# Transformer block: differential cross-attention, top-p expert mixture, gated cross-attention, quantised feed-forward

A Trainium2 kernel in raw Bass, and a series of changes to it. Each change is traced through the code, then its result is given.

Each engine runs one hand-written instruction stream, and every dependency between streams is a named semaphore that one side increments and the other awaits by count. The sync queue loads inputs and the expert weights into the two slots of `raw`; the tensor engine does all products and transposes into the eight banks of `ps`; the scalar and vector engines evacuate those banks, and Pool computes inverse roots and the low halves of the split weights. A first attention phase feeds a router and a loop of 64 tiles (two halves of the rows, eight experts, four column tiles each), in which `up` results are rectified, split into `hhi` and `hlo`, multiplied down and accumulated into `acc`. Before and between tiles, the units of `PREP` prepare the second attention through banks 6, 7, 0, 1 and 3, with `prep_ready`, `pevac_a` and `pevac_d` counting products and evacuations. A gated second attention and a quantised feed-forward follow.

## The inputs

The reference program's inputs, by name, type and shape:

~~~text
x: float32 [2, 512, 128]
ctx_1024: float32 [2, 77, 128]
mask_BxS2_bk0: bool [2, 77]
g_xattn: float32 [2]
g_ffn: float32 [2]
L0_xattn_Wq: float32 [128, 128]
L0_xattn_Wk: float32 [64, 128]
L0_xattn_Wv: float32 [128, 128]
L0_xattn_Wo: float32 [128, 128]
L0_xattn_lambda_q1: float32 [64]
L0_xattn_lambda_k1: float32 [64]
L0_xattn_lambda_q2: float32 [64]
L0_xattn_lambda_k2: float32 [64]
L0_ffn_Wr: float32 [128, 8]
L0_ffn_br: float32 [8]
L0_ffn_W1: float32 [8, 128, 512]
L0_ffn_b1: float32 [8, 512]
L0_ffn_W2: float32 [8, 512, 128]
L0_ffn_b2: float32 [8, 128]
L1_xattn_Wq: float32 [128, 1024]
L1_xattn_Wkv: float32 [128, 2048]
L1_xattn_Wo: float32 [1024, 128]
L1_xattn_bo: float32 [128]
L1_ffn_clip_x: float32 [1]
L1_ffn_clip_down: float32 [1]
L1_ffn_w_gate: float32 [352, 128]
L1_ffn_w_up: float32 [352, 128]
L1_ffn_w_down: float32 [128, 352]
~~~

## The kernel

This version passes the check below. Parts that the changes do not touch are left out, as marked.

~~~python
import math
from contextlib import ExitStack
import concourse.bass as bass
from concourse import mybir
F32 = mybir.dt.float32
F32R = mybir.dt.float32r
BF16 = mybir.dt.bfloat16
U8 = mybir.dt.uint8
ALU = mybir.AluOpType
ACT = mybir.ActivationFunctionType
AX = mybir.AxisListType.X
P = 128
B, N, D = 2, 512, 128
S = 77
T = B * N
NTILE = T // P
HD = D // 2
E, F = 8, 512
FT = F // P
H1, DH = 16, 64
INNER = H1 * DH
NI = INNER // P
HS = H1 * S
NB = -(-HS // P)
I = 352
IT = 3
ILAST = I - 2 * P
LAMBDA_INIT = 0.8 - 0.6 * math.exp(-0.3 * 12)
EPS = 1e-5
TOP_P = 0.8
QMAX = 127.0
MAGIC = 1.5 * 2.0 ** 23
NEG = -3.4028234663852886e38
CH_T0 = [0, 2, 4, 6]
BATCH = [0, 1, 0, 0, 0, 1, 1, 1]
CAUSAL = S - N + 1
assert (N // P - 1) * P - 1 + CAUSAL <= 0, "rows before the last tile see no context token"
HT = T // 2
HTILE = HT // P
HG = [(0, 6), (6, 6), (12, 4)]
G3 = [(0, 3), (3, 3), (6, 2)]
EARLY = dict(ctxT=B * S, wkT2=2 * HD, wvT=D, woT=D, wq=D)
LATE = dict(b1T=E * FT, b2T=E, wr=E, gsc=6, br=E, bo=D, lam=4 * HD)
def ranges(widths):
    at, found = 0, {}
    for name, w in widths.items():
        found[name] = (at, at + w)
        at += w
    return found, at
def build(nc, x, early, late, mask, l1w_in, ffnw_in, experts, out):
    st = ExitStack()
    with st:
        def sb(name, shape, dt=F32):
            return st.enter_context(nc.sbuf_tensor(name, shape, dt))
        def sem(name):
            return st.enter_context(nc.semaphore(name))
        ps = st.enter_context(nc.psum_tensor("ps", [P, 8, 512], F32))
        gates_dram = nc.dram_tensor("gates_dram", (E, T), F32).ap()
        b1_dram = nc.dram_tensor("b1_dram", (E * FT, P), F32).ap()
# ... lines 60 to 66 left out
        def of(t, at, name):
            return t[:, at[name][0]:at[name][1]]
        ctxT, wkT2, wvT, woT, wq0_sb = (of(early_sb, early_at, n) for n in EARLY)
        b1T, b2T, wr_in, gsc, br_bc, bo_bc, lam_flat = (of(late_sb, late_at, n) for n in LATE)
# ... lines 71 to 88 left out
        VV = sb("VV", [S, B, 2, D])
# ... lines 90 to 107 left out
        G = sb("G", [P, 3, HT])
        wr0 = sb("wr0", [P, E])
        wr_sb = sb("wr_sb", [P, E])
        b1rows = sb("b1rows", [E * FT, P])
        raw = sb("raw", [P, 2, F + FT * D])
        w1r = sb("w1r", [P, 2, F])
# ... lines 114 to 125 left out
        WF = 2 * IT * D + I
# ... lines 127 to 133 left out
        VO = kvo[:].rearrange("p (b j d) -> p b j d", b=B, j=NB)
        hqb = kvo[:, 0:IT * T // 2].bitcast(BF16).rearrange("p (i t) -> p i t", i=IT)
        A1 = sb("A1", [P, B, H1, S])
        VOT = sb("VOT", [P, B, H1 * S])
# ... lines 138 to 140 left out
        SC = sb("SC", [P, B, H1, S])
        PR = sb("PR", [P, B, H1 * S])
        PTB = [A1[:].rearrange("p b h s -> p (b h s)")[:, 0:NB * P].rearrange("p (j d) -> p j d", d=P),
# ... lines 144 to 173 left out
        names = """x_loaded0 x_loaded1 x_loaded2 early_loaded late_loaded mask_loaded l1wa_loaded l1wb_loaded
            ffnw_loaded pool_const mask_ready dve_step pool_step
            xnb_ready b1_loaded2 lam_summed tanh_ready lam_exp tgli_ready kv0_ready kv0_evac v0_ready v0_evac vv_ready a0_ready a0_evac vv_evac
            ve_ready rstd_ready xn_ready xt_ready xt_evac xt_evac_d sc0_ready nmx0_ready exp0_ready w_ready wt_ready wt_evac
            pv_ready sq_ready rms_ready wt_evac_d x1_ready x2t_ready xhi_ready xlo_ready xt2_evac
            logit_ready lgsub_ready lgexp_ready gate_ready gt_ready gt_evac gt_stored
            prep_ready pevac_a pevac_d usum_ready u_ready urow_evac row_added
            acct_ready x2_ready xb_ready vo_ready vo_evac
            wmx_ready wqf_ready wgu_ready wgu_evac wq_ready wq_evac sd_evac
            x1t_ready x1t_evac sc1_ready sc1_masked nmx1_ready exp1_ready pr_ready pt_ready pt_evac pv1_ready x3_ready
            xmx_ready xmxa_ready sxi_ready qf_a qf_d qt_ready q_ready gu_ready sl_ready h_ready hmx_ready hmxa_ready
            shi_ready hqf_ready hqf_ready_p hqb_ready dn_ready o_ready out_ready out_stored
            raw_loaded0 raw_loaded1 b1_loaded wr0_loaded b1t_ready b1_evac b1_stored g_loaded0 g_loaded1 g_loaded2
            w1_folded b1_placed whi_ready w1_split w2_split wr_ready up_done hi_ready lo_ready down_done y_mul y_done""".split()
        s = {n: sem(n) for n in names}
        TILES = 2 * E * FT
        LAG = 3
        UPB = [0, 1, 2]
        YB = [4, 5] * 8
        X2B = [5, 2, 3, 3]
        X2C = [0, 0, 0, 2 * P]
        PVB = [3, 4, 6, 7]
        GB = 3
        GTB = [7, 3]
        ACCB = [6, 0]
        SIDE = [6, 7]
        def adds(k):
            return k - k // E
        def same_bank(k):
            return max((j for j in range(k) if YB[j] == YB[k]), default=-1)
        def tile_of(n):
            return n // (E * FT), n // FT % E, n % FT
        PREP = ([("kT", a, n, 0, 6 + u % 2) for u, (a, n) in enumerate(G3)]
                + [("A", a, n, par, (6, 0, 6)[u] + par) for u, (a, n) in enumerate(G3) for par in range(2)]
                + [("vT", a, n, 0, 3) for a, n in G3]
                + [("VOT", a, n, par, SIDE[par]) for a, n in G3 for par in range(2)])
        N_A, N_VT, N_VOT = len(G3), 3 * len(G3), 4 * len(G3)
        def on_act(u):
            return u + 1 - N_A
        SCB = [7, 6, 3]
        VOU = [(b, j0, nj) for b in range(B) for j0, nj in ((0, 4), (4, 4), (8, 2))]
        GUB = 2
        XMB, HMB = 7, 0
        HQ_DVE, HQ_POOL = 0, 4
        def prep_copies(unit, copy):
            kind, n0, cnt, par, bank = unit
            if kind in ("kT", "vT"):
                dst = (kT1 if kind == "kT" else vT1)[:, n0:n0 + cnt, :]
                return copy(dst.rearrange("p i d -> p (i d)"), ps[:, bank, 0:cnt * B * S], 1.0)
            src = ps[:, bank, 0:cnt * B * S].rearrange("p (i b s) -> p i b s", b=B, s=S)
            dst = A1[:] if kind == "A" else VOT[:].rearrange("p b (h s) -> p b h s", s=S)
            dst = dst.rearrange("p b (i two) s -> p i two b s", two=2)[:, n0:n0 + cnt, par, :, :]
            return copy(dst, src, DH ** -0.5 if kind == "A" else 1.0)
        def part_of(n):
            return range(0, 4) if n == 0 else range(4, NB)
        block = st.enter_context(nc.Block())
        @block.sync
        def _(eng):
            xv = x.rearrange("b (t p) d -> p b t d", p=P)
            eng.dma_start(xs[:, 0:2, :], xv[:, :, 3, :]).then_inc(s["x_loaded0"], 16)
            eng.dma_start(early_sb[:], early).then_inc(s["early_loaded"], 16)
            eng.dma_start(xs[:, 2:4, :], xv[:, 0, 0:2, :]).then_inc(s["x_loaded1"], 16)
            eng.dma_start(late_sb[:], late).then_inc(s["late_loaded"], 16)
            def load_expert(e):
                if e >= 2:
                    eng.wait_ge(s["w1_split"], e - 1)
                    eng.wait_ge(s["w2_split"], e - 1)
                loaded = s[f"raw_loaded{e % 2}"]
                eng.dma_start(w1r[:, e % 2, :], experts[e, 0:1, 0:F].broadcast_to([P, F])).then_inc(loaded, 16)
                eng.dma_start(raw[:, e % 2, :], experts[e, :, :]).then_inc(loaded, 16)
            def load_gates(k):
                half, e = divmod(k, E)
                if k >= 3:
                    eng.wait_ge(s["y_mul"], k - 2)
                eng.dma_start(G[:, k % 3, :], gates_dram[e:e + 1, half * HT:(half + 1) * HT].broadcast_to([P, HT])).then_inc(
                    s[f"g_loaded{k % 3}"], 16)
            def store_gates(half):
                eng.wait_ge(s["gt_evac"], half + 1)
                eng.dma_start(gates_dram[:, half * HT:(half + 1) * HT], gateT[half]).then_inc(s["gt_stored"], 16)
                eng.wait_ge(s["gt_stored"], 16 * (half + 1))
            load_expert(0)
            b1_0 = late_at["b1T"][0]
            eng.dma_start(vot_row[:, 0:F].rearrange("a (f p) -> a f p", p=P),
                          late[:, b1_0:b1_0 + FT].rearrange("p (a f) -> a f p", a=1), allow_slow_non_contiguous=True).then_inc(
                              s["b1_loaded"], 16)
            eng.dma_start(l1w[:, 0:2 * INNER], l1w_in[:, 0:2 * INNER]).then_inc(s["l1wa_loaded"], 16)
            eng.dma_start(xs[:, 4:5, :], xv[:, 0, 2:3, :]).then_inc(s["x_loaded2"], 16)
            eng.dma_start(xs[:, 5:8, :], xv[:, 1, 0:3, :]).then_inc(s["x_loaded2"], 16)
            late_w0 = late_at["wr"][0]
            eng.dma_start(wr0[:], late[0:1, late_w0:late_w0 + E].broadcast_to([P, E])).then_inc(s["wr0_loaded"], 16)
            load_expert(1)
            eng.dma_start(mask_u8[:].rearrange("p b s -> p (b s)"), mask).then_inc(s["mask_loaded"], 16)
            eng.dma_start(l1w[:, 2 * INNER:], l1w_in[:, 2 * INNER:]).then_inc(s["l1wb_loaded"], 16)
            eng.wait_ge(s["b1_stored"], 16)
            for e0, n, row in B1[1:]:
                eng.dma_start(row[:, 0:n * F], b1_dram[FT * e0:FT * (e0 + n), :].rearrange("(a f) p -> a (f p)", a=1)).then_inc(
                    s["b1_loaded2"], 16)
            load_expert(2)
            eng.wait_ge(s["prep_ready"], N_VT)
            eng.dma_start(wf_raw, ffnw_in).then_inc(s["ffnw_loaded"], 16)
            load_expert(3)
            store_gates(0)
            for k in range(3):
                load_gates(k)
            load_expert(4)
            load_expert(5)
            load_gates(3)
            load_expert(6)
            load_gates(4)
            load_expert(7)
            for k in range(5, E):
                load_gates(k)
            store_gates(1)
            for k in range(E, 2 * E):
                load_gates(k)
            ov = out.rearrange("b (t p) d -> p b t d", p=P)
            eng.wait_ge(s["out_ready"], 1)
# ... lines 291 to 296 left out
        def _(eng):
            steps = [0]
            def step(ins):
                steps[0] += 1
                ins.then_inc(s["pool_step"], 1)
                eng.wait_ge(s["pool_step"], steps[0])
            def inv_root(n, t0, t1):
                eng.wait_ge(s["ve_ready"], n)
                eng.tensor_tensor(rstd[:, t0:t1], ve[:, t0:t1], mhalf[:, t0:t1], ALU.pow).then_inc(s["rstd_ready"], 1)
            def inv_rms(c):
                t0, t1 = CH_T0[c], CH_T0[c] + 2
                eng.wait_ge(s["sq_ready"], c + 1)
                step(eng.tensor_scalar(ms[:, t0:t1], ss[:, t0:t1], 1.0 / D, EPS, ALU.mult, ALU.add))
                eng.tensor_tensor(rms[:, t0:t1], ms[:, t0:t1], mhalf[:, t0:t1], ALU.pow).then_inc(s["rms_ready"], 1)
            def fold_rows(e):
                eng.wait_ge(s[f"raw_loaded{e % 2}"], 32 * (e // 2 + 1))
                w1 = raw[:, e % 2, 0:F]
                eng.tensor_tensor(w1, w1, w1r[:, e % 2, :], ALU.subtract).then_inc(s["w1_folded"], 1)
            def low1(e):
                eng.wait_ge(s["whi_ready"], 2 * e + 1)
                eng.tensor_tensor(w1lo[:, e, :], raw[:, e % 2, 0:F], w1hi[:, e, :].bitcast(F32), ALU.subtract).then_inc(
                    s["w1_split"], 1)
            def low2(e):
                eng.wait_ge(s["whi_ready"], 2 * e + 2)
                eng.tensor_tensor(w2lo[:, e, :], raw[:, e % 2, F:], w2hi[:, e, :].bitcast(F32), ALU.subtract).then_inc(
                    s["w2_split"], 1)
            step(eng.memset(mhalf[:], -0.5))
            step(eng.memset(ident[:], 0.0))
            eng.affine_select(out=ident[:], in_=ident[:], compare_op=ALU.not_equal, fill=1.0, base=0,
                              pattern=[[-1, P]], channel_multiplier=1).then_inc(s["pool_const"], 1)
            step(eng.memset(tie[:], -1e-37))
            eng.affine_select(out=tie[:], in_=tie[:], compare_op=ALU.is_ge, fill=0.0, base=0,
                              pattern=[[1, E], [-1, E]], channel_multiplier=0).then_inc(s["pool_const"], 1)
            inv_root(1, 0, 2)
            inv_root(2, 2, 4)
            fold_rows(0)
            inv_rms(0)
            inv_rms(1)
            inv_root(3, 0, 2)
            low1(0)
            inv_root(4, 2, 4)
            low2(0)
            fold_rows(1)
            low1(1)
            low2(1)
            inv_root(5, 4, 8)
            eng.wait_ge(s["mask_loaded"], 16)
            step(eng.tensor_scalar(maskadd[:], mask_u8[:], -1.0, -NEG, ALU.add, ALU.mult))
            eng.affine_select(out=maskadd[:], in_=maskadd[:], compare_op=ALU.is_ge, fill=NEG,
                              base=(N // P - 1) * P + CAUSAL - 1, pattern=[[0, B], [-1, S]],
                              channel_multiplier=1).then_inc(s["mask_ready"], 1)
            for e in range(2, E):
                fold_rows(e)
                if e == 6:
                    inv_rms(3)
                low1(e)
                if e == 6:
                    inv_root(6, 4, 6)
                low2(e)
                if e == 5:
                    inv_rms(2)
                if e == 6:
                    inv_root(7, 6, 8)
            eng.wait_ge(s["wmx_ready"], 1)
            for c in range(7):
                w = D if c < 6 else I
                last = eng.tensor_scalar(wqf[:, c * D:c * D + w], wf_raw[:, c * D:c * D + w], winv[:, c:c + 1],
                                         MAGIC, ALU.mult, ALU.add)
            last.then_inc(s["wqf_ready"], 1)
            inv_root(8, 0, 2)
            eng.wait_ge(s["urow_evac"], 1)
            step(eng.tensor_tensor(urow[:], urow[:], tbo[:].unsqueeze(1).broadcast_to([P, B, D]), ALU.add))
# ... lines 369 to 372 left out
            def add_y(k):
                eng.wait_ge(s["y_mul"], k + 1)
                eng.wait_ge(s["y_done"], adds(k - 1))
                eng.tensor_tensor(acc[:], acc[:], ytmp[:, k % 2, :], ALU.add).then_inc(s["y_done"], 1)
            add_y(E + 1)
            add_y(E + 2)
            inv_root(9, 2, 4)
            for k in range(E + 3, 2 * E - 2):
                add_y(k)
            inv_root(10, 0, 2)
            inv_root(11, 4, 6)
            inv_root(12, 6, 8)
            eng.wait_ge(s["shi_ready"], 1)
            half, it = divmod(HQ_POOL, IT)
# ... lines 387 to 389 left out
        def _(eng):
            def copy(dst, src, scale):
                return eng.activation(dst, src, ACT.Copy, scale=scale)
            def xt_evac(n, bank, t0, w):
                eng.wait_ge(s["xt_ready"], n)
                eng.activation(xT[:, t0:t0 + w], ps[:, bank, 0:w], ACT.Copy).then_inc(s["xt_evac"], 1)
            def exps(c):
                eng.wait_ge(s["nmx0_ready"], c + 1)
                for j in range(2):
                    for h in range(2):
                        i = 2 * (CH_T0[c] + j) + h
                        last = eng.activation(E0[:, CH_T0[c] + j, h, :], ps[:, PVB[c], (2 * j + h) * S:(2 * j + h + 1) * S],
                                              ACT.Exp, bias=nmx0[:, i:i + 1], accum_out=se0[:, i:i + 1])
                last.then_inc(s["exp0_ready"], 1)
            def wt_evac(c):
                bank = c if c < 2 else PVB[c]
                eng.wait_ge(s["wt_ready"], c + 1)
                t0 = CH_T0[c] % HTILE
                eng.activation(wT[:, t0:t0 + 2, :].rearrange("p t d -> p (t d)"), ps[0:S, bank, 0:2 * P], ACT.Copy).then_inc(
                    s["wt_evac"], 1)
            def squares(c):
                eng.wait_ge(s["pv_ready"], c + 1)
                for j in range(2):
                    t = CH_T0[c] + j
                    last = eng.activation(xn[:, t, :], ps[:, PVB[c], 2 * j * D:(2 * j + 1) * D], ACT.Square,
                                          accum_out=ss[:, t:t + 1])
                last.then_inc(s["sq_ready"], 1)
# ... lines 417 to 424 left out
            def high1(e):
                eng.wait_ge(s["b1_placed"], e + 1)
                eng.activation(w1hi[:, e, :], raw[:, e % 2, 0:F], ACT.Copy).then_inc(s["whi_ready"], 1)
            def high2(e):
                eng.activation(w2hi[:, e, :], raw[:, e % 2, F:], ACT.Copy).then_inc(s["whi_ready"], 1)
            def prep_evac(u):
                eng.wait_ge(s["prep_ready"], u + 1)
                prep_copies(PREP[u], copy).then_inc(s["pevac_a"], 1)
            def high_input(c):
                eng.wait_ge(s["x2t_ready"], c + 1)
                eng.activation(xhi[:, 256 * c:256 * (c + 1)], ps[:, X2B[c], X2C[c]:X2C[c] + 256], ACT.Copy).then_inc(s["xhi_ready"], 1)
            def input_copy(c):
                eng.wait_ge(s["xlo_ready"], c + 1)
                copy(xT[:, 256 * c:256 * (c + 1)], ps[:, X2B[c], X2C[c]:X2C[c] + 256], 1.0).then_inc(s["xt2_evac"], 1)
            def router_exp(half):
                eng.wait_ge(s["lgsub_ready"], half + 1)
                eng.activation(pr[:], lg[:], ACT.Exp).then_inc(s["lgexp_ready"], 1)
            def gates_evac(half):
                eng.wait_ge(s["gt_ready"], half + 1)
                eng.activation(gateT[half], ps[0:E, GTB[half], :], ACT.Copy).then_inc(s["gt_evac"], 1)
            def context_sum(b):
                eng.wait_ge(s["pevac_a"], on_act(len(PREP) - 1))
                if b == 1:
                    eng.wait_ge(s["usum_ready"], 1)
                eng.activation(scrap, VOT[:, b, :], ACT.Copy, scale=1.0 / S, accum_out=usum[:, b:b + 1]).then_inc(
                    s["usum_ready"], 1)
# ... lines 451 to 459 left out
            def row_evac():
                eng.wait_ge(s["u_ready"], 1)
                eng.activation(urow[:].rearrange("p b d -> p (b d)"), ps[:, SIDE[1], 0:B * P], ACT.Copy,
                               scale=gth[:, 1:2]).then_inc(s["urow_evac"], 1)
            def wgu_evac(n):
                eng.wait_ge(s["wgu_ready"], n + 1)
                eng.activation(wguT[:, n, :, :].rearrange("p t d -> p (t d)"), ps[:, SIDE[n], 0:IT * P], ACT.Copy,
                               bias=-MAGIC).then_inc(s["wgu_evac"], 1)
            def wd_evac():
                eng.wait_ge(s["wq_ready"], 1)
                eng.activation(wdT[:, 0:2, :].rearrange("p t d -> p (t d)"), ps[:, SIDE[0], 0:2 * P], ACT.Copy, bias=-MAGIC)
                eng.activation(wdT[0:ILAST, 2, :], ps[0:ILAST, SIDE[0], 2 * P:3 * P], ACT.Copy, bias=-MAGIC).then_inc(
                    s["wq_evac"], 1)
                eng.activation(sdg[:], ps[:, SIDE[0], 3 * P:4 * P], ACT.Copy, scale=gth[:, 3:4]).then_inc(s["sd_evac"], 1)
# ... lines 474 to 490 left out
            eng.activation(kv0T[:, 0, :], ps[:, 7, 0:B * S], ACT.Copy).then_inc(s["kv0_evac"], 1)
            xt_evac(1, 0, 0, 256)
            eng.wait_ge(s["a0_ready"], 1)
            eng.activation(A0[:].rearrange("p b h s -> p h b s"), ps[:, 6:8, 0:B * S].rearrange(
                "p h (b s) -> p h b s", b=B), ACT.Copy, scale=HD ** -0.5).then_inc(s["a0_evac"], 1)
            eng.wait_ge(s["v0_ready"], 1)
            eng.activation(kv0T[:, 1, :], ps[:, 2, 0:B * S], ACT.Copy).then_inc(s["v0_evac"], 1)
            eng.wait_ge(s["late_loaded"], 16)
            eng.activation(gth[:, 0:4], gsc[:, 0:4], ACT.Tanh)
            eng.activation(gth[:, 4:6], gsc[:, 4:6], ACT.Tanh, scale=0.5).then_inc(s["tanh_ready"], 1)
            eng.wait_ge(s["lam_summed"], 1)
            eng.activation(lam_e[:], lam_s[:], ACT.Exp).then_inc(s["lam_exp"], 1)
            exps(0)
            eng.wait_ge(s["b1t_ready"], 1)
            eng.activation(b1rows[:], ps[0:E * FT, 2, 2 * P:3 * P], ACT.Copy).then_inc(s["b1_evac"], 1)
            exps(1)
            vvp = ps[0:S, 5, :].rearrange("p (b a d) -> p b a d", b=B, a=2)
            eng.wait_ge(s["vv_ready"], 1)
            eng.activation(VV[:, :, 0, :], vvp[:, :, 0, :], ACT.Copy)
            eng.wait_ge(s["tgli_ready"], 1)
            eng.activation(VV[:, :, 1, :], vvp[:, :, 1, :], ACT.Copy, scale=tgli[0:S, :]).then_inc(s["vv_evac"], 1)
            place_b1(0)
            squares(0)
            wt_evac(1)
            high1(0)
            eng.wait_ge(s["b1_evac"], 1)
            eng.dma_start(b1_dram, b1rows[:]).then_inc(s["b1_stored"], 16)
            squares(1)
            high2(0)
            prep_evac(N_A)
            prep_evac(N_A + 1)
            high_input(0)
            prep_evac(N_A + 2)
            prep_evac(N_A + 3)
            high_input(1)
            input_copy(0)
            input_copy(1)
            for n in range(TILES):
                eng.wait_ge(s["up_done"], n + 1)
                if n >= 4:
                    eng.wait_ge(s["down_done"], n - 3)
                eng.activation(hhi[:, n % 4, :], ps[:, UPB[n % 3], :], ACT.Relu).then_inc(s["hi_ready"], 1)
                if n == 1:
                    router_exp(0)
                if n in (0, 5, 8, 11, 14, 17, 20):
                    place_b1(max((n + 1) // 3, 1))
                    high1(max((n + 1) // 3, 1))
                if n in (1, 6, 9, 12, 15, 18, 21):
                    high2(max(n // 3, 1))
                if n == 3:
                    prep_evac(N_A + 4)
                    prep_evac(N_A + 5)
                if n == 5:
                    xt_evac(2, 3, HT, HT)
                if n == 6:
                    gates_evac(0)
                if n in (8, 9):
                    exps(n - 6)
                if n in (10, 12, 14):
                    prep_evac(N_VT + (n - 10) // 2)
                if n in (13, 14):
                    wt_evac(n - 11)
                if n in (16, 17):
                    squares(n - 14)
                if n in (21, 23, 25):
                    for u in range(2):
                        prep_evac(N_VOT + n - 21 + u)
                if n in (24, 27):
                    high_input(2 + (n - 24) // 3)
                if n in (25, 28):
                    input_copy(2 + (n - 25) // 3)
                if n == 26:
                    context_sum(0)
                if n == 30:
                    router_exp(1)
                if n == 31:
                    context_sum(1)
                if n in (27, 28, 29, 30, 32, 33):
# ... lines 569 to 609 left out
        def _(eng):
            def tr(dst, src, n=P):
                return eng.transpose(dst, src, ident[0:n, 0:n])
            def mm(dst, lhsT, rhs, start=True, stop=True):
                return eng.matmul(dst, lhsT, rhs, start=start, stop=stop)
            def spread(dst, col):
                return mm(dst, col.broadcast_to([P, P]), ident[:])
            def first_transposes(ready, n, bank, t0, t1):
                eng.wait_ge(s[ready], n)
                for t in range(t0, t1):
                    last = tr(ps[:, bank, (t - t0) * P:(t - t0 + 1) * P], xn[:, t, :])
                last.then_inc(s["xt_ready"], 1)
            def scores(c):
                if c == 1:
                    eng.wait_ge(s["xt_evac_d"], 1)
                else:
                    eng.wait_ge(s["xt_evac"], 1 if c == 0 else 2)
                for j in range(2):
                    t = CH_T0[c] + j
# ... lines 629 to 631 left out
            def weights_transposed(c):
                bank = c if c < 2 else PVB[c]
                eng.wait_ge(s["w_ready"], c + 1)
                for j in range(2):
                    last = tr(ps[0:S, bank, j * P:(j + 1) * P], Wt[:, CH_T0[c] + j, :])
                last.then_inc(s["wt_ready"], 1)
# ... lines 638 to 647 left out
            def input_transposes(c):
                eng.wait_ge(s["xn_ready"], 3 + c)
                if c == 1:
                    eng.wait_ge(s["b1_evac"], 1)
                if c == 2:
                    eng.wait_ge(s["pevac_a"], on_act(N_VOT - 1))
                if c == 3:
                    eng.wait_ge(s["xt2_evac"], 3)
                for j in range(2):
                    last = tr(ps[:, X2B[c], X2C[c] + j * P:X2C[c] + (j + 1) * P], xn[:, CH_T0[c] + j, :])
                last.then_inc(s["x2t_ready"], 1)
            def product(u, m):
                kind, n0, cnt, par, bank = PREP[u]
                rows, i = slice(par * DH, (par + 1) * DH), n0 + m
                dst = ps[:, bank, m * B * S:(m + 1) * B * S]
                if kind in ("kT", "vT"):
                    o = (INNER if kind == "vT" else 0) + i * P
                    done = mm(dst, wkv1_sb[:, o:o + P], ctxT)
                elif kind == "A":
                    done = mm(dst, wq1T[rows, i, :], kT1[rows, i, :])
                else:
                    done = mm(dst, wo1_sb[rows, i, :], vT1[rows, i, :])
                if m == cnt - 1:
                    done.then_inc(s["prep_ready"], 1)
            def prep_keys(u):
                if u == 0:
                    eng.wait_ge(s["l1wa_loaded"], 16)
                if u == 2:
                    eng.wait_ge(s["pevac_d"], 1)
                for m in range(PREP[u][2]):
                    product(u, m)
            def prep_pair(u):
                if u < N_VT:
                    eng.wait_ge(s["pevac_d"], N_A)
                if u == N_A + 2:
                    eng.wait_ge(s["wt_evac"], 1)
                if u in (N_A + 4, N_VOT + 2, N_VOT + 4):
                    eng.wait_ge(s["pevac_a"], on_act(u - 1))
                if u == N_VOT:
                    eng.wait_ge(s["pevac_a"], on_act(u - 1))
                    eng.wait_ge(s["x1_ready"], 4)
                for m in range(PREP[u][2]):
                    product(u, m)
                    product(u + 1, m)
            def prep_values(u):
                if u == N_VT:
                    eng.wait_ge(s["l1wb_loaded"], 16)
                    eng.wait_ge(s["xt_evac"], 2)
                else:
                    eng.wait_ge(s["pevac_a"], on_act(u - 1))
                for m in range(PREP[u][2]):
                    product(u, m)
            def logits(half):
                eng.wait_ge(s["xt2_evac"], 2 * half + 2)
                eng.wait_ge(s["wr_ready"], 1)
                if half == 0:
                    eng.wait_ge(s["x1_ready"], 1)
                for j in range(HTILE):
                    t = half * HTILE + j
                    last = mm(ps[:, GB, j * E:(j + 1) * E], xT[:, t * P:(t + 1) * P], wr_sb[:])
                last.then_inc(s["logit_ready"], 1)
            def gates_transposed(half):
                eng.wait_ge(s["gate_ready"], half + 1)
                for j in range(HTILE):
                    last = tr(ps[0:E, GTB[half], j * P:(j + 1) * P], gate[:, half * HTILE + j, :])
                last.then_inc(s["gt_ready"], 1)
            def vo(v):
                b, j0, nj = VOU[v]
                eng.wait_ge(s["pevac_a"], on_act(len(PREP) - 1))
                if v >= 2:
                    eng.wait_ge(s["vo_evac"], v - 1)
                for m in range(nj):
                    w = min(P, HS - (j0 + m) * P)
                    last = tr(ps[0:w, SIDE[v % 2], m * P:(m + 1) * P], VOT[:, b, (j0 + m) * P:(j0 + m) * P + w])
                last.then_inc(s["vo_ready"], 1)
            def wgu_transposed(n):
                eng.wait_ge(s["wqf_ready"], 1)
                eng.wait_ge(s["vo_evac"], len(VOU) - 1 + n)
                for t in range(IT):
                    c = n * IT + t
                    last = tr(ps[:, SIDE[n], t * P:(t + 1) * P], wqf[:, c * D:(c + 1) * D])
                last.then_inc(s["wgu_ready"], 1)
            def wd_transposed():
                eng.wait_ge(s["wgu_evac"], 1)
                for t in range(IT):
                    w = P if t < 2 else ILAST
                    tr(ps[0:w, SIDE[0], t * P:(t + 1) * P], wqf[:, 6 * D + t * P:6 * D + t * P + w])
                spread(ps[:, SIDE[0], 3 * P:4 * P], wsc[:, 6:7]).then_inc(s["wq_ready"], 1)
            def context_rows():
                eng.wait_ge(s["usum_ready"], B)
                eng.wait_ge(s["wgu_evac"], 2)
                for b in range(B):
                    last = spread(ps[:, SIDE[1], b * P:(b + 1) * P], usum[:, b:b + 1])
                last.then_inc(s["u_ready"], 1)
# ... lines 742 to 761 left out
            def attend1(b, j0, j1):
                eng.wait_ge(s["pt_evac"], b + 1)
                for j in range(j0, j1):
                    w = min(P, HS - j * P)
                    last = mm(ps[:, SCB[2], (2 + b) * P:(3 + b) * P], PTB[b][0:w, j, :], VO[0:w, b, j, :], j == 0, j == NB - 1)
                if j1 == NB:
                    last.then_inc(s["pv1_ready"], 1)
            eng.wait_ge(s["early_loaded"], 16)
            mm(ps[:, 7, 0:B * S], wkT2, ctxT).then_inc(s["kv0_ready"], 1)
            eng.wait_ge(s["pool_const"], 1)
            first_transposes("xn_ready", 1, 0, 0, 2)
            eng.wait_ge(s["kv0_evac"], 1)
            for h in range(2):
# ... lines 775 to 778 left out
            scores(0)
            first_transposes("xn_ready", 2, 1, 2, 4)
            for b in range(B):
                mm(ps[0:S, 5, b * 256:b * 256 + P], ctxT[:, b * S:(b + 1) * S], wvT)
# ... lines 783 to 796 left out
            prep_keys(2)
            prep_pair(N_A)
            prep_pair(N_A + 2)
            input_transposes(0)
            input_transposes(1)
            def up(n):
# ... lines 803 to 807 left out
                if n == 0:
                    eng.wait_ge(s["pevac_a"], on_act(N_A + 3))
                if n == 2:
                    eng.wait_ge(s["xt2_evac"], 2)
# ... lines 812 to 835 left out
            for n in range(TILES):
# ... lines 837 to 841 left out
                if n == 2:
                    prep_pair(N_A + 4)
                if n == 4:
                    eng.wait_ge(s["lgsub_ready"], 1)
                    first_transposes("xnb_ready", 1, 3, HTILE, NTILE)
                if n == 5:
                    eng.wait_ge(s["pevac_a"], on_act(N_VT - 1))
                    gates_transposed(0)
                if n == 6:
                    eng.wait_ge(s["xt_evac"], 2)
                if n == 7:
                    eng.wait_ge(s["gt_evac"], 1)
                if n in (6, 7):
                    scores(n - 4)
# ... lines 856 to 875 left out
                if n == 37:
                    context_rows()
                    eng.wait_ge(s["y_done"], adds(E - 1))
                    eng.wait_ge(s["gt_evac"], 2)
                    for t in range(HTILE):
                        last = tr(ps[:, GB, t * P:(t + 1) * P], acc[:, t * P:(t + 1) * P])
                    last.then_inc(s["acct_ready"], 1)
                if n == 40:
                    eng.wait_ge(s["xn_ready"], 7)
                    eng.wait_ge(s["sd_evac"], 1)
                    for t in range(2):
# ... lines 887 to 945 left out
        def _(eng):
            steps = [0]
            def step(ins):
                steps[0] += 1
                ins.then_inc(s["dve_step"], 1)
                return steps[0]
            def after(n):
                eng.wait_ge(s["dve_step"], n)
# ... lines 954 to 961 left out
            def normalise(n, t0, t1):
                eng.wait_ge(s["rstd_ready"], n)
                for j in range(t0, t1):
                    last = eng.tensor_scalar(xn[:, j, :], xs[:, j, :], mv[:, j, 0:1], rstd[:, j:j + 1], ALU.subtract, ALU.mult)
                return last
            def normalise_input(c):
                t0 = CH_T0[c]
                eng.memset(xn[:, t0:t0 + 2, 0:1], 1.0)
                eng.wait_ge(s["rstd_ready"], 3 + c if c < 2 else 4 + c)
                for j in range(2):
                    t = t0 + j
                    last = eng.scalar_tensor_tensor(xn[:, t, 1:], xs[:, t, 1:], mv[:, t, 0:1],
                                                    rstd[:, t:t + 1].broadcast_to([P, D - 1]), ALU.subtract, ALU.mult)
                last.then_inc(s["xn_ready"], 1)
            def copy(dst, src, scale):
                if scale != 1.0:
                    return eng.tensor_scalar(dst, src, scale, None, ALU.mult)
                return eng.tensor_copy(dst, src)
            def prep_evac(u):
                eng.wait_ge(s["prep_ready"], u + 1)
                prep_copies(PREP[u], copy).then_inc(s["pevac_d"], 1)
            def row_max(c):
                eng.wait_ge(s["sc0_ready"], c + 1)
                eng.tensor_reduce(nmx0[:, 4 * c:4 * c + 4], ps[:, PVB[c], 0:4 * S].rearrange("p (h s) -> p h s", s=S), AX,
                                  ALU.max, negate=True).then_inc(s["nmx0_ready"], 1)
# ... lines 987 to 995 left out
            def residual1(c):
                eng.wait_ge(s["rms_ready"], c + 1)
                for j in range(2):
                    t = CH_T0[c] + j
                    last = eng.scalar_tensor_tensor(xs[:, t, :], ps[:, PVB[c], (2 * j + 1) * P:2 * (j + 1) * P], rms[:, t:t + 1],
                                                    xs[:, t, :], ALU.mult, ALU.add)
                last.then_inc(s["x1_ready"], 1)
            def stats1(c):
                eng.wait_ge(s["x1_ready"], c + 1)
                norm_stats(CH_T0[c], CH_T0[c] + 2)
            def low_input(c):
                t = slice(256 * c, 256 * (c + 1))
                eng.wait_ge(s["xhi_ready"], c + 1)
                eng.tensor_tensor(xlo[:, t], ps[:, X2B[c], X2C[c]:X2C[c] + 256], xhi[:, t].bitcast(F32), ALU.subtract).then_inc(
                    s["xlo_ready"], 1)
# ... lines 1011 to 1054 left out
            def add_y(k):
                eng.wait_ge(s["y_mul"], k + 1)
                if k >= 2:
                    eng.wait_ge(s["y_done"], adds(k - 1))
                eng.tensor_tensor(acc[:], acc[:], ytmp[:, k % 2, :], ALU.add).then_inc(s["y_done"], 1)
# ... lines 1060 to 1076 left out
            def residual3(b):
                eng.wait_ge(s["pv1_ready"], b + 1)
                eng.scalar_tensor_tensor(xs[:, b, :], ps[:, SCB[2], (2 + b) * P:(3 + b) * P], gth[:, 1:2], xs[:, b, :],
                                         ALU.mult, ALU.add).then_inc(s["x3_ready"], 1)
            eng.wait_ge(s["x_loaded0"], 16)
            norm_stats(0, 2)
            normalise(1, 0, 2).then_inc(s["xn_ready"], 1)
            eng.wait_ge(s["x_loaded1"], 16)
            norm_stats(2, 4)
            eng.wait_ge(s["late_loaded"], 16)
            after(step(eng.tensor_tensor(lam_pr[:], lam_in[:, 0:2, :], lam_in[:, 2:4, :], ALU.mult)))
            eng.tensor_reduce(lam_s[:], lam_pr[:], AX, ALU.add).then_inc(s["lam_summed"], 1)
            normalise(2, 2, 4).then_inc(s["xn_ready"], 1)
            eng.wait_ge(s["xt_ready"], 2)
            eng.tensor_copy(xT[:, 256:512], ps[:, 1, 0:256]).then_inc(s["xt_evac_d"], 1)
            row_max(0)
            eng.wait_ge(s["tanh_ready"], 1)
            eng.tensor_scalar(tgli[:], gth[:, 0:1], 1.0 - LAMBDA_INIT, None, ALU.mult).then_inc(s["tgli_ready"], 1)
            eng.wait_ge(s["lam_exp"], 1)
            after(step(eng.tensor_tensor(nlam[:], lam_e[:, 1:2], lam_e[:, 0:1], ALU.subtract)))
            after(step(eng.tensor_scalar(nlam[:], nlam[:], LAMBDA_INIT, None, ALU.subtract)))
            row_max(1)
            weights(0)
            eng.wait_ge(s["wt_ready"], 1)
            eng.tensor_copy(wT[:, 0:2, :].rearrange("p t d -> p (t d)"), ps[0:S, 0, 0:2 * P]).then_inc(s["wt_evac_d"], 1)
            weights(1)
            prep_evac(0)
            eng.tensor_scalar(sig127[:], gth[:, 4:6], 0.5 / QMAX, 0.5 / QMAX, ALU.mult, ALU.add)
            tbo_step = step(eng.tensor_scalar(tbo[:], bo_bc, gth[:, 1:2], None, ALU.mult))
            residual1(0)
            stats1(0)
            prep_evac(1)
            residual1(1)
            normalise_input(0)
            stats1(1)
            prep_evac(2)
            low_input(0)
            normalise_input(1)
            eng.wait_ge(s["wr0_loaded"], 16)
            after(step(eng.tensor_tensor(wr_sb[:], wr_in, wr0[:], ALU.subtract)))
            eng.tensor_copy(wr_sb[0:1, :], br_bc[0:1, :]).then_inc(s["wr_ready"], 1)
            low_input(1)
            for n in range(TILES):
                eng.wait_ge(s["hi_ready"], n + 1)
                eng.scalar_tensor_tensor(hlo[:, n % 4, :], ps[:, UPB[n % 3], :], 0.0, hhi[:, n % 4, :].bitcast(F32),
                                         ALU.max, ALU.subtract).then_inc(s["lo_ready"], 1)
                half, e, ft = tile_of(n)
                if n == 0:
                    router(0, 1)
                if n == 1:
                    eng.wait_ge(s["x_loaded2"], 32)
                    norm_stats(4, 8)
                if n in (1, 2, 3):
                    router(0, n + 1)
                if n == 3:
                    normalise(5, 4, 8).then_inc(s["xnb_ready"], 1)
                if n in (7, 8):
                    row_max(n - 5)
                if n == 9:
# ... lines 1136 to 1163 left out
                if n == 39:
                    normalise(8, 0, 2).then_inc(s["xn_ready"], 1)
                    gated(8)
                if n == 40:
                    eng.wait_ge(s["xn_ready"], 7)
                    x2b = step(eng.tensor_tensor(xs[:, 0:2, :], xs[:, 0:2, :], tbo[:].unsqueeze(1).broadcast_to([P, 2, D]),
                                                 ALU.add))
# ... lines 1171 to 1221 left out
            def h_part(u):
                half, it = divmod(u, IT)
                return slice(0, P if it < 2 else ILAST), it, slice(half * HT, (half + 1) * HT)
            def largest(u):
                rows = P if u % IT < 2 else ILAST
                eng.wait_ge(s["h_ready"], u + 1)
                return step(eng.tensor_reduce(hmx[0:rows, u:u + 1], hq[h_part(u)], AX, ALU.max, apply_absolute_value=True))
            for u in range(2 * IT):
                it = u % IT
# ... lines 1231 to 1245 left out
            def clipped_below(u, n):
                after(n)
                h = hqb[h_part(u)]
                eng.tensor_scalar(h, h, -QMAX - 1.0, None, ALU.max).then_inc(s["hqb_ready"], 1)
# ... lines 1250 to 1272 left out
def kernel(**inputs):
# ... lines 1274 to 1278 left out
    def rows(v):
        v = v.reshape(1, -1)
        return _np.broadcast_to(v, (P, v.shape[1]))
    def tiles(w):
        return w.reshape(-1, P, w.shape[1]).transpose(1, 0, 2).reshape(P, -1)
    def padded(w):
        return tiles(_np.concatenate([w, _np.ones((IT * P - I, D), w.dtype)]))
    early = dict(ctxT=a["ctx_1024"].reshape(B * S, D).T, wkT2=_np.concatenate([a["L0_xattn_Wk"].T] * 2, axis=1),
                 wvT=a["L0_xattn_Wv"].T, woT=a["L0_xattn_Wo"].T, wq=a["L0_xattn_Wq"])
# ... lines 1288 to 1304 left out
    for name, v in sent.items():
        v = _np.ascontiguousarray(v)
        arrays[f"in_{name}"] = v
        args.append(nc.dram_tensor(f"in_{name}", v.shape, _mybir.dt.from_np(v.dtype), kind="ExternalInput").ap())
    args.append(nc.dram_tensor("out_0", (B, N, D), F32, kind="ExternalOutput").ap())
    build(nc, *args)
    r = _run(nc, [arrays], core_ids=[0])
    return r.results[0]["out_0"]
~~~

## The check

Each version is built for the chip and then run in the instruction-level simulator with its race detector on. The run must end, and the outputs must be finite and agree with the reference within bounds. A version can fail by a data race (a PSUM bank conflict among them), a semaphore race, a deadlock, NaN or inf, wrong values, a read of memory that it has not written, or a refusal by the build. The simulator fills memory that was never written with NaN and refuses most reads of bytes that still belong to an earlier tile.

## Change 1, to the kernel above

~~~diff
--- before.py
+++ after.py
@@ -209,7 +209,7 @@
                 + [("VOT", a, n, par, SIDE[par]) for a, n in G3 for par in range(2)])
         N_A, N_VT, N_VOT = len(G3), 3 * len(G3), 4 * len(G3)
         def on_act(u):
-            return u + 1 - N_A
+            return u
         SCB = [7, 6, 3]
         VOU = [(b, j0, nj) for b in range(B) for j0, nj in ((0, 4), (4, 4), (8, 2))]
         GUB = 2
@@ -264,6 +264,8 @@
             load_expert(1)
             eng.dma_start(mask_u8[:].rearrange("p b s -> p (b s)"), mask).then_inc(s["mask_loaded"], 16)
             eng.dma_start(l1w[:, 2 * INNER:], l1w_in[:, 2 * INNER:]).then_inc(s["l1wb_loaded"], 16)
+            eng.wait_ge(s["b1_evac"], 1)
+            eng.dma_start(b1_dram, b1rows[:]).then_inc(s["b1_stored"], 16)
             eng.wait_ge(s["b1_stored"], 16)
             for e0, n, row in B1[1:]:
                 eng.dma_start(row[:, 0:n * F], b1_dram[FT * e0:FT * (e0 + n), :].rearrange("(a f) p -> a (f p)", a=1)).then_inc(
@@ -331,15 +333,16 @@
             inv_root(2, 2, 4)
             fold_rows(0)
             inv_rms(0)
+            low1(0)
             inv_rms(1)
             inv_root(3, 0, 2)
-            low1(0)
             inv_root(4, 2, 4)
+            eng.wait_ge(s["xn_ready"], 4)
             low2(0)
             fold_rows(1)
+            inv_root(5, 4, 8)
             low1(1)
             low2(1)
-            inv_root(5, 4, 8)
             eng.wait_ge(s["mask_loaded"], 16)
             step(eng.tensor_scalar(maskadd[:], mask_u8[:], -1.0, -NEG, ALU.add, ALU.mult))
             eng.affine_select(out=maskadd[:], in_=maskadd[:], compare_op=ALU.is_ge, fill=NEG,
@@ -513,9 +516,9 @@
             squares(0)
             wt_evac(1)
             high1(0)
-            eng.wait_ge(s["b1_evac"], 1)
-            eng.dma_start(b1_dram, b1rows[:]).then_inc(s["b1_stored"], 16)
             squares(1)
+            prep_evac(1)
+            prep_evac(2)
             high2(0)
             prep_evac(N_A)
             prep_evac(N_A + 1)
@@ -678,7 +681,7 @@
                     product(u, m)
             def prep_pair(u):
                 if u < N_VT:
-                    eng.wait_ge(s["pevac_d"], N_A)
+                    eng.wait_ge(s["pevac_a"], on_act(N_A - 1))
                 if u == N_A + 2:
                     eng.wait_ge(s["wt_evac"], 1)
                 if u in (N_A + 4, N_VOT + 2, N_VOT + 4):
@@ -1105,11 +1108,9 @@
             tbo_step = step(eng.tensor_scalar(tbo[:], bo_bc, gth[:, 1:2], None, ALU.mult))
             residual1(0)
             stats1(0)
-            prep_evac(1)
             residual1(1)
             normalise_input(0)
             stats1(1)
-            prep_evac(2)
             low_input(0)
             normalise_input(1)
             eng.wait_ge(s["wr0_loaded"], 16)
~~~

The change moves `prep_evac(1)` and `prep_evac(2)` from the vector to the scalar engine, renumbers `on_act`, moves the `b1_dram` store to the sync queue, and reorders the Pool stream with a wait on `xn_ready`. Two things are to be checked: whether every `pevac_a` and `pevac_d` wait still covers the copies its reader needs, and whether `xn_ready` reaches 4 without needing Pool's later work.

`N_A` is 3, and `PREP` puts units 0, 1 and 2 in banks 6, 7 and 6. The vector engine now copies unit 0 alone, so `pevac_d` reaches 1. The scalar engine copies units 1, 2, 3 and on in order, so `pevac_a` at u covers units 1 to u, which is `return u`. The other printed `pevac_a` waits name a unit through `on_act`, so they shift with it. `prep_keys(2)` rewrites bank 6 behind `pevac_d` at 1. `prep_pair(N_A)` waits for `on_act(N_A - 1)`, 2, so banks 7 and 6 are free; unit 0's part of `kT1` is covered by the wait in `prep_keys(2)`, earlier on that stream.

The fourth `xn_ready` comes from `normalise_input(1)`, behind `rms_ready` at 2, `xhi_ready` at 1 and `rstd_ready` at 4. Pool posts its share in `inv_rms(1)` and `inv_root(4, 2, 4)`, both ahead of the new wait. `high_input(0)` posts `xhi_ready`; it follows `prep_evac(N_A + 1)` and needs `input_transposes(0)`, hence `xn_ready` at 3 and `rstd_ready` at 3. The moved `low1(0)` needs `high1(0)`, issued ahead of `squares(1)`. No link of this chain waits for `low2(0)`. The moved `inv_root(5, 4, 8)` needs `norm_stats(4, 8)` in the vector engine's tile 1, a tile of expert 0, while `low1(1)` and `low2(1)` serve expert 1; `fold_rows(1)` stays ahead of it. On the sync queue the moved store follows its own wait on `b1_evac`, and the loads through `B1[1:]` still wait for `b1_stored` at 16.

Verdict: it passes the check.

Result: the version passed the check.

## Change 2, to the kernel above

~~~diff
--- before.py
+++ after.py
@@ -264,6 +264,8 @@
             load_expert(1)
             eng.dma_start(mask_u8[:].rearrange("p b s -> p (b s)"), mask).then_inc(s["mask_loaded"], 16)
             eng.dma_start(l1w[:, 2 * INNER:], l1w_in[:, 2 * INNER:]).then_inc(s["l1wb_loaded"], 16)
+            eng.wait_ge(s["b1_evac"], 1)
+            eng.dma_start(b1_dram, b1rows[:]).then_inc(s["b1_stored"], 16)
             eng.wait_ge(s["b1_stored"], 16)
             for e0, n, row in B1[1:]:
                 eng.dma_start(row[:, 0:n * F], b1_dram[FT * e0:FT * (e0 + n), :].rearrange("(a f) p -> a (f p)", a=1)).then_inc(
~~~

The change adds to the sync queue a wait on `b1_evac` and a store of `b1rows` to `b1_dram`, while the scalar queue keeps its own store. Two things are to be checked: whether the two stores to `b1_dram` are ordered against each other, and whether `b1_stored` at 16 means that every write to `b1_dram` has landed before the loads through `B1[1:]` read it.

The sync queue reaches its new wait without any earlier wait: the calls `load_expert(0)` and `load_expert(1)` skip theirs because `e >= 2` is false. It issues its store of `b1rows` once `b1_evac` is 1. The scalar engine raises that count itself, then works through `exps(1)`, `squares(0)` and `high1(0)`, waits for `b1_evac` at 1 and issues the same store to the same 32 rows of `b1_dram`. Neither store waits for `b1_stored`. They lie on two DMA queues, and the Trainium skill's DMA page leaves only a waited completion count to order such transfers. The two writes of `b1_dram` are therefore unordered: a data race.

Each store adds 16 to `b1_stored`, so the total is 32 while the loads through `B1[1:]` wait for 16. Eight engine completions from each store also make 16, with rows still missing. This second fault needs increments from the scalar queue's store, whose issue already conflicts, so the write against write is met first. The overlap alone lays down equal bytes on a chip; the mixed count can let a load read stale rows.

Verdict: it fails with a data race.

Result: the version failed with a data race.

~~~text
RaceCondition: Single-core race (core 0)
WRITE(b1_dram) without proper synchronization with prior op WRITE(b1_dram) that updates b1_stored to 16, but this WRITE only waited on b1_stored >= 0. Both are SDMA packets (numbered per (queue, engine) ring, over the whole run, in the order their producers registered them): prior is packets on HWDGE queue of SP (qSPDynamicHW) engines 0,1,2,3,4,5,6,7,8,9,10,11,12,13,14,15 (#15 on engine 0); current is packets on HWDGE queue of Activation (qActDynamicHW) engines 0,1,2,3,4,5,6,7,8,9,10,11,12,13,14,15 (#0 on engine 0): different DMA queues, and nothing but a waited semaphore orders packets across [cut]
[cut]
~~~

## Change 3, on top of change 1

~~~diff
--- before.py
+++ after.py
@@ -333,16 +333,15 @@
             inv_root(2, 2, 4)
             fold_rows(0)
             inv_rms(0)
-            low1(0)
             inv_rms(1)
             inv_root(3, 0, 2)
+            low1(0)
             inv_root(4, 2, 4)
-            eng.wait_ge(s["xn_ready"], 4)
             low2(0)
             fold_rows(1)
-            inv_root(5, 4, 8)
             low1(1)
             low2(1)
+            inv_root(5, 4, 8)
             eng.wait_ge(s["mask_loaded"], 16)
             step(eng.tensor_scalar(maskadd[:], mask_u8[:], -1.0, -NEG, ALU.add, ALU.mult))
             eng.affine_select(out=maskadd[:], in_=maskadd[:], compare_op=ALU.is_ge, fill=NEG,
~~~

The change restores Pool's earlier order, with `low1(0)` after `inv_root(3, 0, 2)` and `inv_root(5, 4, 8)` after `low2(1)`, and drops the wait on `xn_ready`. Two things are to be checked: whether every Pool access that followed the dropped wait is ordered by some other semaphore, and whether `low1(1)` and `low2(1)` can finish without anything that needs `rstd_ready` at 5.

Next behind the dropped wait stood `low2(0)`, `fold_rows(1)`, `low1(1)`, `low2(1)` and `inv_root(5, 4, 8)`. The low parts read `raw` and the high parts behind `whi_ready` at 2, 3 and 4; `fold_rows(1)` waits for `raw_loaded1` at 32; `inv_root(5, 4, 8)` waits for `ve_ready` at 5, from `norm_stats(4, 8)`, which follows `normalise_input(1)` on the vector stream, so all Pool work after it still comes behind the fourth `xn_ready`. None of them touches `xn`. `normalise_input(0)` and `normalise_input(1)` read `rstd[:, 0:4]`, while this `inv_root` writes columns 4 to 7; Pool's next write to columns 0 and 1 is `inv_root(8, 0, 2)`, behind `ve_ready` at 8. The later `low1(0)` finds `whi_ready` at 1 already, since `high1(0)` precedes `squares(1)`, which `inv_rms(1)` awaited.

`whi_ready` reaches 3 and 4 through `high1(1)` and `high2(1)`, issued by the scalar engine in tiles 0 and 1. `rstd_ready` at 5 is awaited by `normalise(5, 4, 8)`, in the vector engine's tile 3 behind `hi_ready` at 4. The fourth `Relu` follows both high copies on the scalar stream, so they never depend on that consumer. `low1(1)` and `low2(1)` finish, and `inv_root(5, 4, 8)` follows.

Verdict: it passes the check.

Result: the version passed the check.
